# Offset-sampled convolution, normalization and generated depthwise taps over eight images

A Trainium2 kernel in raw Bass, and a series of changes to it. Each change is traced through the code, then its result is given.

The kernel walks 96 chunks, twelve for each of eight images, with one instruction stream per engine. The sync queue loads `xv`, makes partition-shifted copies of rows (`sr` into `sh`, `yr` into `yh`) and stores the output; TensorE runs the offset, deform, depthwise and small statistics matmuls into the PSUM tensors `z`, `dc`, `dw` and `sm`; ScalarE evacuates them; VectorE samples neighbours into `sr`; gpsimd computes norms, pads and weights and adds the residual by DMA. `sr` holds three chunk slots with even image columns in 0 to 95, odd ones in 97 to 192 and pads in 96 and 193. Semaphores carry every cross-engine order: `sampled`, `s_pads` and `s_sh` around the shifts, `dcn_mm` and `y_done` around deform, `small` and `small_rd` around the statistics bank `sm`.

## The inputs

The reference program's inputs, by name, type and shape:

~~~text
x: float32 [8, 32, 192, 192]
L0_conv_w_off: float32 [64, 32, 3, 3]
L0_conv_b_off: float32 [64]
L0_conv_w_dcn: float32 [32, 32, 3, 3]
L0_conv_b_dcn: float32 [32]
L1_conv_w1: float32 [32, 64]
L1_conv_b1: float32 [64]
L1_conv_w2: float32 [64, 288]
L1_conv_b2: float32 [288]
~~~

## The kernel

This version passes the check below. Parts that the changes do not touch are left out, as marked.

~~~python
from contextlib import ExitStack
import numpy as np
import concourse.bass as bass
from concourse import mybir
F32 = mybir.dt.float32
BF16 = mybir.dt.bfloat16
U16 = mybir.dt.uint16
ALU = mybir.AluOpType
ACT = mybir.ActivationFunctionType
P = 128
C = 32
G = P // C
B, H, W = 8, 192, 192
HW = H * W
WP = W + 2
NB = 4
CHUNKS = H // (G * NB)
TOTAL = B * CHUNKS
HALF = NB // 2
N = NB * W
BLOCKS = H // G
HID = 64
EPS = 1e-5
CNT = HW // G
STILES = 8
SW = HW // G // STILES
XS, SS, YS, HS = 3, 3, 17, 4
ABOVE, MID, BELOW = 0, 1, 2
BANK = 512
Q = 2
CQ = C // Q
PAIRS = W // 2
PW = PAIRS + 2
OW = PAIRS + 1
DCN_STEP = 3
DW_STEP = 19
LAST = TOTAL - 1
TAIL = TOTAL - DW_STEP
TAPS = Q * 2 * 2 * 2
K_AVG, K_EYE, K_CEN = slice(0, P), slice(P, P + CQ), slice(P + CQ, P + CQ + TAPS)
K_SIGN = slice(P + CQ + TAPS, P + CQ + TAPS + 1)
K_ALL = P + CQ + TAPS + 1
SUMS, M_REL, M_SQ, V_ALL, V_EPS = slice(0, 2), *(slice(i, i + 1) for i in range(2, 6))
C_XM, C_OB, C_DB, C_YM, C_HID, C_TAP, C_WB = 0, 2, 4, 6, 8, 9, 9 + TAPS
BANDS = [(g, o) for o in range(2) for g in range(G) if 0 <= g - o <= 2]
LOADED, LOADED_LATE = 16 * 6, 16 * 5
X_STEPS, Y_STEPS = 7, 11
LERPS = 7
PADDED = 4
def x_dmas(n):
    return 3 + (n % CHUNKS in (0, CHUNKS - 1))
def s_dmas(n):
    return 2 + (n % CHUNKS % SS == 0) + 2 * (n % CHUNKS == CHUNKS - 1)
def r_dmas(n):
    return 1
def h_dmas(n):
    return 3 if n % CHUNKS == CHUNKS - 1 or n % YS == YS - 1 else 2
def ring(n, slots, dmas):
    return 16 * sum(dmas(m) for m in range(n % slots, n + 1, slots))
EDGES = 4
STAGED = -(-STILES * SW // (Q * PW))
def y_rows(b):
    return sum(2 + (CHUNKS * m % YS > (CHUNKS * m + CHUNKS - 1) % YS) for m in range(b))
def pads_set(n):
    b, j = divmod(n, CHUNKS)
    return PADDED * b + (min(j, 2) + 1 if j < CHUNKS - 1 else PADDED)
def split_cols(first):
    at = first // 2 if first % 2 else PAIRS + first // 2
    return slice(at, at + PAIRS)
def small_order():
    order = [("xm", 0), ("ob", 0)]
    for b in range(B + 1):
        if b:
            order += [("ym", b - 1), ("hid", b - 1), ("tap", b - 1), ("wb", b - 1)]
        if b + 1 < B:
            order += [("xm", b + 1), ("ob", b + 1)]
    return {key: i for i, key in enumerate(order)}
SMALL = small_order()
def block_kernel(nc, x, planes, w_off, b_off, w_dcn, b_dcn, w1, b1, w2, b2, consts, xr, w_edge, pivots, w1x, out):
    with ExitStack() as ctx:
        def sb(name, shape, dt=F32):
            return ctx.enter_context(nc.sbuf_tensor(name, shape, dt))
        def sem(name):
            return ctx.enter_context(nc.semaphore(name))
# ... lines 85 to 149 left out
        z = ctx.enter_context(nc.psum_tensor("z", [P, 2, 2, BANK], F32))
        dc = ctx.enter_context(nc.psum_tensor("dc", [P, Q, BANK], F32))
        dw = ctx.enter_context(nc.psum_tensor("dw", [P, BANK], F32))
        sm = ctx.enter_context(nc.psum_tensor("sm", [P, BANK], F32))
# ... lines 154 to 204 left out
        lines = x.rearrange("b h c w -> b (h c) w")
        def blocks_of(b, first, count):
            return lines[b, first:first + P * count, :].rearrange("(k p) w -> p k w", p=P)
        def wait(eng, s, value):
            if value > 0:
                eng.wait_ge(s, value)
        def first_tile(t, i):
            return t[:].rearrange("p k q w -> p (k q w)")[:, SW * i:SW * (i + 1)]
        def s_at(n):
            return n % SS * NB
        def y_at(n):
            return n % YS * NB
        def h_at(n):
            return n % HS * NB
        def late(n):
            if n == LAST:
                spare = nb[0][:].rearrange("p v k w -> p (v k w)")[:, 0:NB * Q * PW]
                return spare.rearrange("p (k q w) -> p k q w", q=Q, w=PW)
            return yh[:, h_at(n):h_at(n) + NB]
        def dw_bank(c, q):
            return z[:, (c - TAIL) % 2, q, 0:NB * OW] if c >= TAIL else dw[:, 0:NB * OW]
        @block.sync
        def _(sp):
            def x_load(n):
                b, j = divmod(n, CHUNKS)
                k = j * NB
                wait(sp, x_free, n - XS + 1)
                v, done = xv[n % XS], x_in[n % XS]
                for view in range(3):
                    line, k0, k1 = P * k + C * (view - 1), 0, NB
                    if j == 0 and view == ABOVE:
                        sp.dma_start(v[C:P, view, 0, 1:W + 1], lines[b, 0:P - C, :]).then_inc(done, 16)
                        k0 = 1
                    if j == CHUNKS - 1 and view == BELOW:
                        sp.dma_start(v[0:P - C, view, NB - 1, 1:W + 1],
                                     lines[b, H * C - P + C:H * C, :]).then_inc(done, 16)
                        k1 = NB - 1
                    sp.dma_start(v[:, view, k0:k1, 1:W + 1],
                                 blocks_of(b, line + P * k0, k1 - k0)).then_inc(done, 16)
            def st_load(b, i):
                wait(sp, st_used, b * STILES + i - 1)
                if b == 1 and i == 0:
                    sp.wait_ge(first_sum, STILES)
                sp.dma_start(st[i % 2][:], planes[b, i]).then_inc(st_in[i % 2], 16)
            def s_shift(n):
                b, j = divmod(n, CHUNKS)
                k, done = s_at(n), s_sh[n % SS]
                sp.wait_ge(sampled, n + 1)
                sp.wait_ge(s_pads, SS * b + min(j + 1, SS))
                wait(sp, dcn_mm, 2 * (n - 2))
                lo, hi = slice(0, P // 2), slice(P // 2, P)
                sp.dma_start(sh[lo, k:k + NB, :], sr[hi, k:k + NB, :]).then_inc(done, 16)
                if j == 0:
                    sp.dma_start(se[hi, b % 2, :], sr[lo, k, :]).then_inc(se_in[b % 2], 16)
                    sp.dma_start(fe[2 * C:3 * C, b % 2, :], sr[0:C, k, :]).then_inc(done, 16)
                    sp.dma_start(sh[hi, k:k + NB - 1, :], sr[lo, k + 1:k + NB, :]).then_inc(done, 16)
                elif k == 0:
                    sp.dma_start(sh[hi, SS * NB - 1, :], sr[lo, 0, :]).then_inc(done, 16)
                    sp.dma_start(sh[hi, 0:NB - 1, :], sr[lo, 1:NB, :]).then_inc(done, 16)
                else:
                    sp.dma_start(sh[hi, k - 1:k + NB - 1, :], sr[lo, k:k + NB, :]).then_inc(done, 16)
                if j == CHUNKS - 1:
                    sp.wait_ge(se_in[b % 2], 16 * (b // 2 + 1))
                    sp.dma_start(sh[hi, k + NB - 1, :], se[hi, b % 2, :]).then_inc(done, 16)
                    sp.dma_start(fe[C:2 * C, b % 2, :], sr[P - C:P, k + NB - 1, :]).then_inc(done, 16)
            def y_shift(n):
                b, j = divmod(n, CHUNKS)
                k, to, done = y_at(n), late(n), y_end if n == LAST else y_sh[n % HS]
                lo, hi = slice(0, P // 2), slice(P // 2, P)
                if j == 0:
                    sp.wait_ge(y_row, y_rows(b + 1))
                    wait(sp, e_in[b % 2], EDGES * 16 * (b // 2))
                    sp.dma_start(yf[hi, b % 2], yr[lo, k]).then_inc(f_in[b % 2], 16)
                if n != LAST:
                    wait(sp, dw_mm, Q * (n - HS + 1))
                sp.dma_start(to[lo], yr[hi, k:k + NB]).then_inc(done, 16)
                if j == CHUNKS - 1:
                    sp.wait_ge(f_in[b % 2], 16 * (b // 2 + 1))
                    sp.dma_start(to[hi, 0:NB - 1], yr[lo, k + 1:k + NB]).then_inc(done, 16)
                    sp.dma_start(to[hi, NB - 1], yf[hi, b % 2]).then_inc(done, 16)
                elif n % YS == YS - 1:
                    sp.dma_start(to[hi, 0:NB - 1], yr[lo, k + 1:k + NB]).then_inc(done, 16)
                    sp.dma_start(to[hi, NB - 1], yr[lo, 0]).then_inc(done, 16)
                else:
                    sp.dma_start(to[hi], yr[lo, k + 1:k + NB + 1]).then_inc(done, 16)
            def store(n):
                b, j = divmod(n, CHUNKS)
                sp.wait_ge(o_done, 2 * (n + 1))
                sp.dma_start(out[b, :, NB * j:NB * j + NB], ot[n % 2][:]).then_inc(o_out[n % 2], 16)
# ... lines 294 to 296 left out
            x_load(0)
            x_load(1)
            for i in range(TOTAL):
                b, o = divmod(i, CHUNKS)
                if 0 <= i - DW_STEP - 1:
                    store(i - DW_STEP - 1)
                for n in (i - DW_STEP + 1, i - DW_STEP + 2):
                    if 0 <= n < TOTAL and (n % CHUNKS == 0) == (n == i - DW_STEP + 1):
                        y_shift(n)
                if i + 2 < TOTAL:
                    x_load(i + 2)
                if i:
                    s_shift(i - 1)
                if b + 1 < B and o < STILES:
                    st_load(b + 1, o)
            y_shift(TAIL + 2)
            store(TAIL - 1)
            y_shift(TAIL + 3)
            store(TAIL)
            s_shift(LAST)
            for n in range(TAIL + 4, TOTAL - CHUNKS):
                y_shift(n)
                store(n - 3)
            store(TOTAL - CHUNKS - 3)
            y_shift(TOTAL - CHUNKS)
            y_shift(LAST)
            for n in range(TOTAL - CHUNKS + 1, LAST):
                y_shift(n)
                store(n - 3)
            for n in range(LAST - 3, TOTAL):
                store(n)
            for s in range(2):
                sp.wait_ge(o_out[s], 16 * TOTAL // 2)
        @block.tensor
        def _(pe):
            halves = (slice(0, 2 * C), slice(2 * C, P))
            quarters = [slice(C * g, C * g + C) for g in range(G)]
            def conv(acc, weights, whole, moved):
                for kx in range(3):
                    for m, view in zip(halves, (whole, moved)):
                        last = nc.tensor.matmul(acc[m], weights[:, kx, :], view[:, :, kx:kx + W],
                                                start=kx == 0, stop=kx == 2)
                return last
            def offsets(n, i):
                b, j = divmod(n, CHUNKS)
                v = xv[n % XS]
                if i == 0:
                    pe.wait_ge(x_in[n % XS], ring(n, XS, x_dmas))
                    pe.wait_ge(pads, pads_set(n))
                    if j == 0:
                        pe.wait_ge(wo_ok, b + 1)
                wait(pe, z_read, 2 * (n - 1) + i + 1)
                for h in range(2):
                    k = slice(HALF * h, HALF * h + HALF)
                    last = conv(z[:, i, h, 0:HALF * W], wos[b % 2][:, i], v[:, ABOVE, k, :], v[:, BELOW, k, :])
                last.then_inc(off_mm, 1)
            def deform(n, q):
                b, j = divmod(n, CHUNKS)
                k = s_at(n)
                if q == 0:
                    if j == 0:
                        pe.wait_ge(wd_ok, b + 1)
                    pe.wait_ge(s_sh[n % SS], ring(n, SS, s_dmas))
                    if j < CHUNKS - 1:
                        pe.wait_ge(s_sh[(n + 1) % SS], ring(n + 1, SS, s_dmas))
                    else:
                        pe.wait_ge(h_pads, 2 * b + 2)
                        pe.wait_ge(we_ok, b + 1)
                wait(pe, y_done, Q * (n - 1) + q + 1)
                weights = wds[b % 2]
                whole, moved = sr[:, k:k + NB], sh[:, k:k + NB]
                for kx in range(3):
                    for r, view in enumerate((whole, moved)):
                        for h in range(2):
                            m = slice(C * (2 * r + h), C * (2 * r + h) + C)
                            cols = split_cols(kx + h)
                            first, final = kx == 0, kx == 2
                            final = final and (r == 0 or j < CHUNKS - 1)
                            last = nc.tensor.matmul(dc[m, q, 0:NB * PAIRS], weights[:, kx, q], view[:, :, cols],
                                                    start=first, stop=final)
                if j == CHUNKS - 1:
                    n3 = (NB - 1) * PAIRS
                    for kx in range(3):
                        for h in range(2):
                            m = slice(C * (2 + h), C * (2 + h) + C)
                            last = nc.tensor.matmul(dc[m, q, n3:n3 + PAIRS], wde[:, kx, q],
                                                    fe[:, b % 2, split_cols(kx + h)], start=False, stop=kx == 2)
                last.then_inc(dcn_mm, 1)
            def depthwise(n, q):
                b, j = divmod(n, CHUNKS)
                if q == 0:
                    if j == 0:
                        pe.wait_ge(wy_ok, b + 1)
                    if n == LAST:
                        pe.wait_ge(y_end, 16 * h_dmas(n))
                    else:
                        pe.wait_ge(y_sh[n % HS], ring(n, HS, h_dmas))
                    if j == CHUNKS - 1:
                        pe.wait_ge(e_in[b % 2], 16 * EDGES * (b // 2 + 1))
                if n < TAIL:
                    wait(pe, o_done, Q * n + q)
                elif n < TAIL + 2:
                    pe.wait_ge(z_read, 2 * LAST + n - TAIL + 1)
                else:
                    pe.wait_ge(o_done, Q * (n - 2) + q + 1)
                acc, k = dw_bank(n, q), y_at(n)
                for t in range(2):
                    for m, view in zip(halves, (yr[:, k:k + NB, q], late(n)[:, :, q])):
                        last = nc.tensor.matmul(acc[m], wy[b % 2][:, q, t], view[:, :, t:t + OW],
                                                start=t == 0, stop=t == 1)
                last.then_inc(dw_mm, 1)
            def small_turn(what, b):
                wait(pe, small_rd, SMALL[what, b])
            def average(what, b, col, src):
                small_turn(what, b)
                for m in quarters:
                    last = nc.tensor.matmul(sm[m, col:col + src.shape[1]], kc[:, K_AVG][:, m], src, start=True, stop=True)
                last.then_inc(small, 1)
            def x_mean(b):
                pe.wait_ge(x_tot, b + 1)
                average("xm", b, C_XM, xn[:, SUMS])
            def idle_products(count):
                for _ in range(count):
                    nc.tensor.matmul(z[:, 0, 0, 0:HALF * W], zero[:, 0:P], zero[:, 0:HALF * W], start=True, stop=True)
            def x_biases(b):
                pe.wait_ge(mr_ok, 2 * b + 1)
                small_turn("ob", b)
                mean = mr[b % 2][:]
                for i in range(2):
                    for g, m in enumerate(quarters):
                        half = slice(C * (g % 2), C * (g % 2) + C)
                        nc.tensor.matmul(sm[m, C_OB + i:C_OB + i + 1], wo_sum[:, i, half], mean, start=True, stop=True)
                for q in range(Q):
                    for m in quarters:
                        last = nc.tensor.matmul(sm[m, C_DB + q:C_DB + q + 1], wd_sum[:, q], mean,
                                                start=True, stop=True)
                last.then_inc(small, 1)
            def y_means(b):
                pe.wait_ge(y_tot, b + 1)
                average("ym", b, C_YM, yn[:, 0:2])
            def hidden(b):
                pe.wait_ge(y_step, Y_STEPS * b + 8)
                if b == 0:
                    pe.wait_ge(loaded_late, LOADED_LATE)
                small_turn("hid", b)
                for m in quarters:
                    for q in range(Q):
                        nc.tensor.matmul(sm[m, C_HID:C_HID + 1], w1r[:, q, m], pooled[:, q:q + 1],
                                         start=q == 0, stop=False)
                    last = nc.tensor.matmul(sm[m, C_HID:C_HID + 1], w1xr[:, m], pooled_x[:], start=False, stop=True)
                last.then_inc(small, 1)
            def taps(b):
                small_turn("tap", b)
                for t in range(TAPS // 2):
                    for m in quarters:
                        last = nc.tensor.matmul(sm[m, C_TAP + t:C_TAP + TAPS:TAPS // 2], w2r[:, t, m], hid[:],
                                                start=True, stop=True)
                last.then_inc(small, 1)
            def y_bias(b):
                pe.wait_ge(wy_ok, b + 1)
                small_turn("wb", b)
                for q in range(Q):
                    for t in range(2):
                        for g, m in enumerate(quarters):
                            half = slice(C * (g % 2), C * (g % 2) + C)
                            last = nc.tensor.matmul(sm[m, C_WB + q:C_WB + q + 1], wy[b % 2][:, q, t, half], my_neg[:],
                                                    start=t == 0, stop=t == 1)
                last.then_inc(small, 1)
            pe.wait_ge(cleared, 5)
            pe.wait_ge(first_in[STILES - 3], 16)
            idle_products(4)
            pe.wait_ge(loaded, LOADED)
            x_mean(0)
            idle_products(2)
            x_biases(0)
# ... lines 472 to 497 left out
            def depthwise_both(n):
                for q in range(Q):
                    depthwise(n, q)
            def deform_both(n):
                for q in range(Q):
                    deform(n, q)
# ... lines 504 to 520 left out
        def _(act):
            def offset(n, i):
                b, j = divmod(n, CHUNKS)
                s = n % 2
                d = (du, dv)[i][s]
                act.wait_ge(off_mm, 2 * n + i + 1)
                wait(act, sampled, n - 1)
                nc.scalar.activation(d[:].rearrange("p (h k) w -> p h (k w)", h=2),
                                     z[:, i, :, 0:HALF * W], ACT.Tanh, bias=ob[b % 2][:, i:i + 1], scale=0.5)\
                    .then_inc(z_read, 1)
                act.wait_ge(z_read, 2 * n + i + 1)
            def side(n, i):
                s = n % 2
                nc.scalar.activation((mu, mv)[i][s][:], (du, dv)[i][s][:], ACT.Relu, scale=-1.0)\
                    .then_inc(prepped, 1)
                if i == 1 and n % CHUNKS in (0, CHUNKS - 1):
                    mirror_row(n)
            def size(n, i):
                d = (du, dv)[i][n % 2]
                nc.scalar.activation(d[:], d[:], ACT.Abs, scale=0.5).then_inc(prepped, 1)
            def sides(n):
                s, v = n % 2, xv[n % XS]
                act.wait_ge(x_in[n % XS], ring(n, XS, x_dmas))
                act.wait_ge(pads, pads_set(n))
                wait(act, sampled, n - 1)
                nc.scalar.activation(nb[s][:, :, :, 1:W], v[:, :, :, 1:W], ACT.Copy)
                nc.scalar.activation(nb[s][:, :, :, 0:1], v[:, :, :, 2:3], ACT.Copy).then_inc(sided, 1)
            def mirror_row(n):
                top = n % CHUNKS == 0
                q, k = (slice(0, C), 0) if top else (slice(P - C, P), NB - 1)
                act.wait_ge(prepped, 4 * n + 3)
                kw = dict(func=ACT.Identity, bias=half[q]) if top else dict(func=ACT.Copy)
                nc.scalar.activation(out=mv[n % 2][q, k, :], in_=zero[q, 0:W], **kw).then_inc(mirror, 1)
            def finish(n, h):
                act.wait_ge(dw_mm, 2 * n + h + 1)
                if h == 0:
                    wait(act, o_out[n % 2], 16 * (n // 2))
                nc.scalar.activation(ot[n % 2][:, :, h], dw_bank(n, h).rearrange("p (k w) -> p k w", w=OW),
                                     ACT.Identity, bias=wb[:, h:h + 1]).then_inc(o_done, 1)
            def x_sums(b, i):
                s = i % 2
                act.wait_ge(st_in[s], (b - 1) * (16 * STILES // 2) + 16 * (i // 2 + 1))
                nc.scalar.activation(st[s][:], st[s][:], ACT.Identity, bias=npiv[:, b:b + 1],
                                     accum_out=xs1[:, i:i + 1]).then_inc(centred, 1)
                act.wait_ge(centred, (b - 1) * STILES + i + 1)
                nc.scalar.activation(st[s][:], st[s][:], ACT.Square,
                                     accum_out=xs2[:, i:i + 1]).then_inc(st_used, 1)
            def evacuate(n):
                b, j = divmod(n, CHUNKS)
                k = y_at(n)
                wait(act, dw_mm, Q * (n - YS + 1))
                if n >= YS:
                    act.wait_ge(y_sh[(n - YS) % HS], ring(n - YS, HS, h_dmas))
                for q in range(Q):
                    act.wait_ge(dcn_mm, Q * n + q + 1)
                    nc.scalar.activation(yr[:, k:k + NB, q, 1:PAIRS + 1],
                                         dc[:, q, 0:NB * PAIRS].rearrange("p (k w) -> p k w", w=PAIRS),
                                         ACT.Identity, bias=db[b % 2][:, q:q + 1],
                                         accum_out=ys1[b % 2][:, q, j:j + 1]).then_inc(y_done, 1)
            def y_square(n):
                b, j = divmod(n, CHUNKS)
                k = y_at(n)
                act.wait_ge(r_in[n % YS], ring(n, YS, r_dmas))
                wait(act, y_sq, n)
                nc.scalar.activation(junk[:].rearrange("p (k q w) -> p k q w", q=Q, w=PAIRS),
                                     yr[:, k:k + NB, :, 1:PAIRS + 1], ACT.Square, bias=nmx[b % 2][:], accum_out=ys2[b % 2][:, j:j + 1])\
                    .then_inc(y_sq, 1)
            def totals(first, second, to_first, to_second, signal):
                nc.scalar.activation(first, first, ACT.Identity, scale=1.0 / CNT, accum_out=to_first)
                nc.scalar.activation(second, second, ACT.Identity, scale=1.0 / CNT,
                                     accum_out=to_second).then_inc(signal, 1)
            def x_totals(b):
                act.wait_ge(st_used, (b + 1) * STILES)
                totals(xs1[:], xs2[:], xn[:, 0:1], xn[:, 1:2], x_tot)
            def y_totals(b):
                act.wait_ge(y_sq, (b + 1) * CHUNKS)
                sums = ys1[b % 2]
                nc.scalar.activation(yj[:, 0:Q], sums[:], ACT.Identity, scale=1.0 / CNT, accum_out=yn[:, 0:1])
                for q in range(Q):
                    nc.scalar.activation(yj[:, Q + q], sums[:, q], ACT.Identity, scale=Q / CNT,
                                         accum_out=ymq[:, q:q + 1])
                nc.scalar.activation(ys2[b % 2][:], ys2[b % 2][:], ACT.Identity, scale=1.0 / CNT,
                                     accum_out=yn[:, 1:2]).then_inc(y_tot, 1)
            def read(what, b, dst, src, func=ACT.Identity, **kw):
                act.wait_ge(small, SMALL[what, b] + 1)
                nc.scalar.activation(dst, src, func, **kw).then_inc(small_rd, 1)
            def hidden_read(b):
                act.wait_ge(small, SMALL["hid", b] + 1)
                for half_of, m in enumerate((slice(0, HID), slice(HID, P))):
                    last = nc.scalar.activation(hid[m, half_of:half_of + 1], sm[m, C_HID:C_HID + 1], ACT.Relu,
                                                bias=b1c[m], scale=1.0 / (2 * G))
                last.then_inc(small_rd, 1)
            def off_bias(b):
                act.wait_ge(small, SMALL["ob", b] + 1)
                nc.scalar.activation(ob[b % 2][:, 0:1], sm[:, C_OB:C_OB + 1], ACT.Identity, bias=bo[:, 0:1],
                                     scale=0.5)
                nc.scalar.activation(ob[b % 2][:, 1:2], sm[:, C_OB + 1:C_OB + 2], ACT.Identity,
                                     bias=bo[:, 1:2], scale=0.5)
                for q in range(Q):
                    last = nc.scalar.activation(db[b % 2][:, q:q + 1], sm[:, C_DB + q:C_DB + q + 1], ACT.Identity,
                                                bias=bd[:, q:q + 1])
                last.then_inc(small_rd, 1)
                act.wait_ge(small_rd, SMALL["ob", b] + 1)
# ... lines 624 to 676 left out
            def finish_both(n):
                for q in range(Q):
                    finish(n, q)
# ... lines 680 to 704 left out
        def _(dve):
            def select(n):
# ... lines 707 to 716 left out
                if j in (0, CHUNKS - 1):
                    dve.wait_ge(mirror, 2 * b + 1 + (j > 0))
                dve.wait_ge(lerp, at + 1)
                nc.vector.copy_predicated(v[:, ABOVE, :, 1:W + 1], m1, v[:, BELOW, :, 1:W + 1]).then_inc(lerp, 1)
                nc.vector.copy_predicated(q[:, ABOVE], m1, q[:, BELOW]).then_inc(lerp, 1)
            def blend(n):
                s, v, q, k = n % 2, xv[n % XS], nb[n % 2], s_at(n)
                at = n * LERPS
                two, own = q[:, ABOVE:MID + 1], v[:, ABOVE:MID + 1, :, 1:W + 1]
                u2 = du[s][:].unsqueeze(1).to_broadcast([P, 2, NB, W])
                dve.wait_ge(lerp, at + 3)
                nc.vector.tensor_tensor(two, two, own, ALU.subtract).then_inc(lerp, 1)
                dve.wait_ge(lerp, at + 4)
                dve.wait_ge(prepped, 4 * n + 4)
                nc.vector.tensor_tensor(two, two, u2, ALU.mult).then_inc(lerp, 1)
                dve.wait_ge(lerp, at + 5)
                nc.vector.tensor_tensor(two, two, own, ALU.add).then_inc(x_free, 1)
                dve.wait_ge(x_free, n + 1)
                nc.vector.tensor_tensor(q[:, ABOVE], q[:, ABOVE], q[:, MID], ALU.subtract).then_inc(lerp, 1)
                dve.wait_ge(lerp, at + 6)
                nc.vector.tensor_tensor(q[:, ABOVE], q[:, ABOVE], dv[s][:], ALU.mult).then_inc(lerp, 1)
                wait(dve, dcn_mm, 2 * (n - 2))
                if n >= SS:
                    dve.wait_ge(s_sh[n % SS], ring(n - SS, SS, s_dmas))
                dve.wait_ge(lerp, at + 7)
                by_parity = sr[:, k:k + NB].rearrange("p k (e w) -> p k e w", e=2)[:, :, :, 0:PAIRS]
                side, own = (q[:, view].rearrange("p k (w e) -> p k e w", e=2) for view in (ABOVE, MID))
                nc.vector.tensor_tensor(by_parity, side, own, ALU.add).then_inc(sampled, 1)
            dve.wait_ge(cleared, 5)
            dve.wait_ge(piv, 1)
            for i in range(STILES):
                dve.wait_ge(first_in[i], 16)
                wait(dve, first_sum, i)
                nc.vector.scalar_tensor_tensor(
                    out=st[0][:], in0=first_tile(yr, i), scalar=npiv[:, 0:1],
                    in1=zero[:, 0:1].to_broadcast([P, SW]), op0=ALU.add, op1=ALU.add,
                    accum_out=xs1[:, i:i + 1]).then_inc(first_sum, 1)
# ... lines 754 to 764 left out
            dve.wait_ge(x_step, X_STEPS)
            nc.vector.tensor_scalar(wos[0][:], wo[:], rx[:], None, ALU.mult).then_inc(wo_ok, 1)
            for i in range(TOTAL):
                select(i)
                blend(i)
        @block.gpsimd
        def _(pool):
            ts, tt = nc.gpsimd.tensor_scalar, nc.gpsimd.tensor_tensor
            def x_norm(b):
                at = b * X_STEPS
                mean = mvx[:, 0:1]
                pool.wait_ge(small_rd, SMALL["xm", b] + 1)
                tt(mx[b % 2][:], mean, npiv[:, b:b + 1], ALU.subtract).then_inc(x_step, 1)
                tt(nmx[b % 2][:], npiv[:, b:b + 1], mean, ALU.subtract).then_inc(x_step, 1)
                tt(xn[:, M_SQ], mean, mean, ALU.mult).then_inc(x_step, 1)
                pool.wait_ge(x_step, at + 3)
                tt(xn[:, V_ALL], mvx[:, 1:2], xn[:, M_SQ], ALU.subtract).then_inc(x_step, 1)
                pool.wait_ge(x_step, at + 4)
                ts(xn[:, V_EPS], xn[:, V_ALL], EPS, None, ALU.add).then_inc(x_step, 1)
                pool.wait_ge(x_step, at + 5)
                tt(rx[:], xn[:, V_EPS], half[:], ALU.pow).then_inc(x_step, 1)
                tt(xdev[b % 2][:], xn[:, 0:1], mean, ALU.subtract).then_inc(x_step, 1)
                pool.wait_ge(x_step, at + 7)
            def x_weights(b):
                tt(mr[b % 2][:], nmx[b % 2][:], rx[:], ALU.mult).then_inc(mr_ok, 1)
                tt(rxs[:], kc[:, K_SIGN], rx[:], ALU.mult).then_inc(mr_ok, 1)
                if b >= 2:
                    pool.wait_ge(off_mm, 2 * CHUNKS * (b - 1))
                if b:
                    ts(wos[b % 2][:], wo[:], rx[:], None, ALU.mult).then_inc(wo_ok, 1)
                if b >= 2:
                    pool.wait_ge(dcn_mm, 2 * CHUNKS * (b - 1))
                ts(wds[b % 2][:], wd[:], rx[:], None, ALU.mult).then_inc(wd_ok, 1)
            def edge_weights(b):
                wait(pool, dcn_mm, Q * CHUNKS * b)
                pool.wait_ge(mr_ok, 2 * b + 2)
                ts(wde[:], wdc[:], rxs[:], None, ALU.mult).then_inc(we_ok, 1)
                pool.wait_ge(we_ok, b + 1)
            def set_pads(n):
                b, j = divmod(n, CHUNKS)
                v, m = xv[n % XS], mx[b % 2]
                wait(pool, off_mm, 2 * (n - XS + 1))
                if j in (0, CHUNKS - 1):
                    wait(pool, x_free, n - XS + 1)
                    if j > 0 and b + 1 < B:
                        pool.wait_ge(x_step, X_STEPS * (b + 2))
                    elif j > 0:
                        pool.wait_ge(wy_ok, b)
                    q, view, k = (slice(0, C), ABOVE, 0) if j == 0 else (slice(P - C, P), BELOW, NB - 1)
                    ts(v[q, view, k, 1:W + 1], zero[q, 0:W], m[q], None, ALU.add).then_inc(x_row, 1)
                    pool.wait_ge(x_row, 2 * b + (1 if j == 0 else 2))
                if j == CHUNKS - 1:
                    pool.sem_inc(pads, 1)
                    return
                for view in (ABOVE, BELOW):
                    last = ts(v[:, view, :, 0:WP:WP - 1],
                              zero[:, 0:2 * NB].rearrange("p (k e) -> p k e", e=2), m[:], None, ALU.add)
                last.then_inc(pads, 1)
            def set_s_pads(n):
                b = n // CHUNKS
                k = s_at(n)
                wait(pool, dcn_mm, 2 * (n - SS + 1))
                ts(sr[:, k:k + NB, PAIRS:WP:OW], zero[:, 0:2 * NB].rearrange("p (k e) -> p k e", e=2),
                   mx[b % 2][:], None, ALU.add).then_inc(s_pads, 1)
            def set_edges(b):
                if b >= 2:
                    pool.wait_ge(dcn_mm, Q * CHUNKS * (b - 1))
                pool.wait_ge(pads, pads_set(CHUNKS * b + 2))
                for at, q in enumerate((slice(0, C), slice(P - C, P))):
                    ts(fe[q, b % 2, :], zero[q, 0:WP], mx[b % 2][q], None, ALU.add).then_inc(h_pads, 1)
                    pool.wait_ge(h_pads, 2 * b + at + 1)
            def y_norm(b):
                at = b * Y_STEPS
                pool.wait_ge(small_rd, SMALL["ym", b] + 1)
                tt(my[:], mvy[:, 0:1], mx[b % 2][:], ALU.add).then_inc(y_step, 1)
                tt(yn[:, M_SQ], mvy[:, 0:1], mvy[:, 0:1], ALU.mult).then_inc(y_step, 1)
                pool.wait_ge(y_step, at + 2)
                tt(yn[:, V_ALL], mvy[:, 1:2], yn[:, M_SQ], ALU.subtract).then_inc(y_step, 1)
                pool.wait_ge(y_step, at + 3)
                ts(yn[:, V_EPS], yn[:, V_ALL], EPS, None, ALU.add).then_inc(y_step, 1)
                pool.wait_ge(y_step, at + 4)
                tt(ry[:], yn[:, V_EPS], half[:], ALU.pow).then_inc(y_step, 1)
                tt(pooled[:], ymq[:], mvy[:, 0:1].to_broadcast([P, Q]), ALU.subtract).then_inc(y_step, 1)
                pool.wait_ge(y_step, at + 6)
                ts(pooled[:], pooled[:], ry[:], None, ALU.mult).then_inc(y_step, 1)
                ts(pooled_x[:], xdev[b % 2][:], ry[:], float(Q), ALU.mult, ALU.mult).then_inc(y_step, 1)
                ts(my_neg[:], my[:], -1.0, None, ALU.mult)
            def set_y_pads(b):
                first, last = CHUNKS * b, CHUNKS * b + CHUNKS - 1
                runs = [(y_at(first), y_at(last) + NB)]
                if y_at(last) < y_at(first):
                    runs = [(y_at(first), YS * NB), (0, y_at(last) + NB)]
                for k0, k1 in runs:
                    ts(yr[:, k0:k1, :, 0:PW:PW - 1].rearrange("p k q e -> p (k q) e"),
                       zero[:, 0:2 * Q * (k1 - k0)].rearrange("p (k e) -> p k e", e=2),
                       my[:], None, ALU.add).then_inc(y_row, 1)
                wait(pool, e_in[b % 2], 16 * EDGES * (b // 2))
                ts(ypad[b % 2][:].rearrange("p q w -> p (q w)"), zero[:, 0:Q * PW], my[:], None,
                   ALU.add).then_inc(y_row, 1)
            def set_y_edges(b):
                n = CHUNKS * b + CHUNKS - 1
                k, to = y_at(n) + NB - 1, late(n)
                pool.wait_ge(y_row, y_rows(b + 1))
                if n == LAST:
                    pool.wait_ge(y_end, 16 * h_dmas(n))
                else:
                    pool.wait_ge(y_sh[n % HS], ring(n, HS, h_dmas))
                for p0 in (P - 3 * CQ, P - CQ):
                    pool.dma_start(yr[p0:p0 + CQ, k], ypad[b % 2][p0:p0 + CQ]).then_inc(e_in[b % 2], 16)
                for p0 in (0, C):
                    pool.dma_start(to[p0:p0 + CQ, NB - 1], ypad[b % 2][p0:p0 + CQ]).then_inc(e_in[b % 2], 16)
            def y_weights(b):
                at = b * Y_STEPS
                pool.wait_ge(small_rd, SMALL["tap", b] + 1)
                tt(tap[:], tapr[:], b2r[:], ALU.add).then_inc(y_step, 1)
                pool.wait_ge(y_step, at + 9)
                ts(tap[:], tap[:], ry[:], None, ALU.mult).then_inc(y_step, 1)
                pool.wait_ge(y_step, at + 10)
                tt(tap[:], tap[:], kc[:, K_CEN], ALU.add).then_inc(y_step, 1)
                pool.wait_ge(y_step, at + 11)
                if b >= 2:
                    pool.wait_ge(dw_mm, 2 * CHUNKS * (b - 1))
                tt(wy[b % 2][:].rearrange("p q t (s c) -> p (q t s) c", c=CQ),
                   kc[:, K_EYE].unsqueeze(1).to_broadcast([P, TAPS, CQ]),
                   tap[:].unsqueeze(2).to_broadcast([P, TAPS, CQ]), ALU.mult).then_inc(wy_ok, 1)
            def add_residual(n):
                b, j = divmod(n, CHUNKS)
                k = y_at(n)
                pool.wait_ge(y_done, Q * (n + 1))
                pool.dma_start(yr[:, k:k + NB], xr[b, j], accum_op=ALU.add).then_inc(r_in[n % YS], 16)
            nc.gpsimd.memset(zero[:], 0.0).then_inc(cleared, 1)
            nc.gpsimd.memset(half[:], -0.5).then_inc(cleared, 1)
            nc.gpsimd.memset(hid[:], 0.0).then_inc(cleared, 1)
            nc.gpsimd.memset(yr[:].rearrange("p k q w -> p (k q w)")[:, STILES * SW:STAGED * Q * PW], 0.0).then_inc(cleared, 1)
            nc.gpsimd.memset(yr[:, STAGED:, :, 0:PW:PW - 1].rearrange("p k q e -> p (k q) e"), 0.0).then_inc(cleared, 1)
            for t, a in ((kc, consts), (wo, w_off), (bo, b_off), (wd, w_dcn), (bd, b_dcn), (wdc, w_edge)):
                pool.dma_start(t[:], a).then_inc(loaded, 16)
            pool.wait_ge(pv_in, 16)
            ts(npiv[:], pv[:], -1.0, None, ALU.mult).then_inc(piv, 1)
            pool.wait_ge(cleared, 5)
            pool.wait_ge(loaded, LOADED)
            tt(wo_sum[:], wo[:, :, 0], wo[:, :, 1], ALU.add).then_inc(w_sums, 1)
            tt(wd_sum[:], wd[:, 0], wd[:, 1], ALU.add).then_inc(w_sums, 1)
            pool.wait_ge(w_sums, 2)
            tt(wo_sum[:], wo_sum[:], wo[:, :, 2], ALU.add).then_inc(w_sums, 1)
            tt(wd_sum[:], wd_sum[:], wd[:, 2], ALU.add).then_inc(w_sums, 1)
            pool.wait_ge(w_sums, 4)
            x_norm(0)
            x_weights(0)
            pool.wait_ge(pads, 1)
            for i in range(TOTAL):
                b, o = divmod(i, CHUNKS)
                if i > DCN_STEP:
                    add_residual(i - DCN_STEP - 1)
                if o == 0:
                    if b == 0:
                        set_pads(i + 1)
                    set_pads(i + 2)
                if o == 0:
                    set_edges(b)
                if o < SS:
                    set_s_pads(i)
                if i == 0:
                    for t, a in ((w1r, w1), (w1xr, w1x), (b1c, b1), (w2r, w2), (b2r, b2)):
# ... lines 929 to 937 left out
                    edge_weights(b)
                if b + 1 < B and o == 10:
                    x_norm(b + 1)
                if o == 10:
                    set_pads(i + 1)
                if b + 1 < B and o == 11:
                    set_pads(i + 1)
                    x_weights(b + 1)
                    set_pads(i + 2)
            for n in range(LAST - DCN_STEP, TOTAL):
                add_residual(n)
            set_y_edges(B - 2)
            y_norm(B - 1)
            set_y_pads(B - 1)
            y_weights(B - 1)
            set_y_edges(B - 1)
def finish_out(got):
    got = np.asarray(got).reshape(B, 2, 2, 2, CQ, BLOCKS, Q, OW)
    image = np.empty((B, CQ, Q, BLOCKS, 2, 2, PAIRS, 2), got.dtype)
    for h in range(2):
        image[..., h] = got[:, :, 1 - h, ..., h:h + PAIRS].transpose(0, 3, 5, 4, 1, 2, 6)
    return np.roll(image.reshape(B, C, H, W), 2, axis=2)
def kernel(x, L0_conv_w_off, L0_conv_b_off, L0_conv_w_dcn, L0_conv_b_dcn, L1_conv_w1, L1_conv_b1,
# ... lines 961 to 972 left out
    def bands(taps):
        full = np.zeros((G, *taps.shape[1:-1], 2, C), taps.dtype)
        for g, o in BANDS:
            full[g, ..., o, :] = taps[g - o]
        return full.reshape(P, *taps.shape[2:-1], 2 * C)
# ... lines 978 to 997 left out
    arrays = {
# ... lines 999 to 1001 left out
        "b_off": asc(np.tile(asc(L0_conv_b_off).reshape(C, 2)[order], (G, 1))),
        "w_dcn": asc(w_dcn.reshape(P, 3, 2, Q, CQ).transpose(0, 1, 3, 2, 4)).reshape(P, 3, Q, C),
        "b_dcn": asc(asc(L0_conv_b_dcn).reshape(CQ, Q)[pc]),
        "w1": asc(np.tile(asc(L1_conv_w1).reshape(CQ, Q, HID)[pc], (1, 1, 2))),
        "b1": asc(np.tile(asc(L1_conv_b1), 2)).reshape(P, 1),
# ... lines 1007 to 1011 left out
        "pivots": asc(np.tile(np.asarray(x)[:, ::Q, 0, 0].T, (P // CQ, 1))),
        "w1x": asc(np.tile(asc(L1_conv_w1).reshape(CQ, Q, HID)[pc, po], (1, 2))),
# ... lines 1014 to 1016 left out
    args = [nc.dram_tensor(name, a.shape, mybir.dt.from_np(a.dtype), kind="ExternalInput").ap()
            for name, a in maps.items()]
    out = nc.dram_tensor("out", (B, P, BLOCKS, Q, OW), F32, kind="ExternalOutput").ap()
# ... lines 1020 to 1023 left out
~~~

## The check

Each version is built for the chip and then run in the instruction-level simulator with its race detector on. The run must end, and the outputs must be finite and agree with the reference within bounds. A version can fail by a data race (a PSUM bank conflict among them), a semaphore race, a deadlock, NaN or inf, wrong values, a read of memory that it has not written, or a refusal by the build. The simulator fills memory that was never written with NaN and refuses most reads of bytes that still belong to an earlier tile.

## Change 1, to the kernel above

~~~diff
--- before.py
+++ after.py
@@ -423,12 +423,11 @@
                 small_turn("ob", b)
                 mean = mr[b % 2][:]
                 for i in range(2):
-                    for g, m in enumerate(quarters):
-                        half = slice(C * (g % 2), C * (g % 2) + C)
-                        nc.tensor.matmul(sm[m, C_OB + i:C_OB + i + 1], wo_sum[:, i, half], mean, start=True, stop=True)
+                    for m in halves:
+                        nc.tensor.matmul(sm[m, C_OB + i:C_OB + i + 1], wo_sum[:, i], mean, start=True, stop=True)
                 for q in range(Q):
-                    for m in quarters:
-                        last = nc.tensor.matmul(sm[m, C_DB + q:C_DB + q + 1], wd_sum[:, q], mean,
+                    for g in range(G):
+                        last = nc.tensor.matmul(sm[C * g:C * g + C, C_DB + q:C_DB + q + 1], wd_sum[:, q], mean,
                                                 start=True, stop=True)
                 last.then_inc(small, 1)
             def y_means(b):
@@ -439,12 +438,10 @@
                 if b == 0:
                     pe.wait_ge(loaded_late, LOADED_LATE)
                 small_turn("hid", b)
-                for m in quarters:
-                    for q in range(Q):
-                        nc.tensor.matmul(sm[m, C_HID:C_HID + 1], w1r[:, q, m], pooled[:, q:q + 1],
-                                         start=q == 0, stop=False)
-                    last = nc.tensor.matmul(sm[m, C_HID:C_HID + 1], w1xr[:, m], pooled_x[:], start=False, stop=True)
-                last.then_inc(small, 1)
+                for q in range(Q):
+                    nc.tensor.matmul(sm[:, C_HID:C_HID + 1], w1r[:, q], pooled[:, q:q + 1], start=q == 0, stop=False)
+                nc.tensor.matmul(sm[:, C_HID:C_HID + 1], w1xr[:], pooled_x[:], start=False, stop=True)\
+                    .then_inc(small, 1)
             def taps(b):
                 small_turn("tap", b)
                 for t in range(TAPS // 2):
~~~

The change widens the offset-bias matmuls in x_biases to 64 output partitions and the matmuls in hidden to all 128, with the q loop outermost. Two things are to be checked: whether the columns of wo_sum[:, i] match the partitions of each half of sm, and whether the C_HID accumulation starts exactly once in every quadrant before its other products are added.

`conv` multiplies `weights[:, kx, :]` into `acc[m]` with `m` from `halves`, so the last axis of `wos`, of `wo` and of `wo_sum` has 64 columns. The old `half` gave columns 0:32 to quarters 0 and 2 and columns 32:64 to quarters 1 and 3. `wo_sum[:, i]` lays columns 0 to 63 in order on partitions 0:64 and again on 64:128, which is the same assignment. The `wd_sum` loop only spells out the quarter slice.

`w1` is tiled by (1, 1, 2) and `w1x` by (1, 2) from HID = 64, so `w1r[:, q]` and `w1xr[:]` have 128 columns. The q = 0 matmul starts on all 128 partitions; by the Trainium skill, page "PSUM — Partial Sum Buffer", it clears the bank's bits in all four quadrants and sets those of its column. The q = 1 and `pooled_x` products follow in TensorE's program order with `start=False` and add. Every quadrant gets one start and two additions, in the old order. The last matmul raises `small` once.

Verdict: it passes the check.

Result: the version passed the check.

## Change 2, on top of change 1

~~~diff
--- before.py
+++ after.py
@@ -64,9 +64,6 @@
 def pads_set(n):
     b, j = divmod(n, CHUNKS)
     return PADDED * b + (min(j, 2) + 1 if j < CHUNKS - 1 else PADDED)
-def split_cols(first):
-    at = first // 2 if first % 2 else PAIRS + first // 2
-    return slice(at, at + PAIRS)
 def small_order():
     order = [("xm", 0), ("ob", 0)]
     for b in range(B + 1):
@@ -303,10 +300,10 @@
                 for n in (i - DW_STEP + 1, i - DW_STEP + 2):
                     if 0 <= n < TOTAL and (n % CHUNKS == 0) == (n == i - DW_STEP + 1):
                         y_shift(n)
+                if i:
+                    s_shift(i - 1)
                 if i + 2 < TOTAL:
                     x_load(i + 2)
-                if i:
-                    s_shift(i - 1)
                 if b + 1 < B and o < STILES:
                     st_load(b + 1, o)
             y_shift(TAIL + 2)
@@ -330,7 +327,6 @@
         @block.tensor
         def _(pe):
             halves = (slice(0, 2 * C), slice(2 * C, P))
-            quarters = [slice(C * g, C * g + C) for g in range(G)]
             def conv(acc, weights, whole, moved):
                 for kx in range(3):
                     for m, view in zip(halves, (whole, moved)):
@@ -369,7 +365,7 @@
                     for r, view in enumerate((whole, moved)):
                         for h in range(2):
                             m = slice(C * (2 * r + h), C * (2 * r + h) + C)
-                            cols = split_cols(kx + h)
+                            cols = slice(kx + h, kx + h + W - 1, 2)
                             first, final = kx == 0, kx == 2
                             final = final and (r == 0 or j < CHUNKS - 1)
                             last = nc.tensor.matmul(dc[m, q, 0:NB * PAIRS], weights[:, kx, q], view[:, :, cols],
@@ -380,7 +376,7 @@
                         for h in range(2):
                             m = slice(C * (2 + h), C * (2 + h) + C)
                             last = nc.tensor.matmul(dc[m, q, n3:n3 + PAIRS], wde[:, kx, q],
-                                                    fe[:, b % 2, split_cols(kx + h)], start=False, stop=kx == 2)
+                                                    fe[:, b % 2, kx + h:kx + h + W - 1:2], start=False, stop=kx == 2)
                 last.then_inc(dcn_mm, 1)
             def depthwise(n, q):
                 b, j = divmod(n, CHUNKS)
@@ -409,9 +405,8 @@
                 wait(pe, small_rd, SMALL[what, b])
             def average(what, b, col, src):
                 small_turn(what, b)
-                for m in quarters:
-                    last = nc.tensor.matmul(sm[m, col:col + src.shape[1]], kc[:, K_AVG][:, m], src, start=True, stop=True)
-                last.then_inc(small, 1)
+                nc.tensor.matmul(sm[:, col:col + src.shape[1]], kc[:, K_AVG], src, start=True, stop=True)\
+                    .then_inc(small, 1)
             def x_mean(b):
                 pe.wait_ge(x_tot, b + 1)
                 average("xm", b, C_XM, xn[:, SUMS])
@@ -445,18 +440,16 @@
             def taps(b):
                 small_turn("tap", b)
                 for t in range(TAPS // 2):
-                    for m in quarters:
-                        last = nc.tensor.matmul(sm[m, C_TAP + t:C_TAP + TAPS:TAPS // 2], w2r[:, t, m], hid[:],
-                                                start=True, stop=True)
+                    last = nc.tensor.matmul(sm[:, C_TAP + t:C_TAP + TAPS:TAPS // 2], w2r[:, t, :], hid[:],
+                                            start=True, stop=True)
                 last.then_inc(small, 1)
             def y_bias(b):
                 pe.wait_ge(wy_ok, b + 1)
                 small_turn("wb", b)
                 for q in range(Q):
                     for t in range(2):
-                        for g, m in enumerate(quarters):
-                            half = slice(C * (g % 2), C * (g % 2) + C)
-                            last = nc.tensor.matmul(sm[m, C_WB + q:C_WB + q + 1], wy[b % 2][:, q, t, half], my_neg[:],
+                        for m in halves:
+                            last = nc.tensor.matmul(sm[m, C_WB + q:C_WB + q + 1], wy[b % 2][:, q, t], my_neg[:],
                                                     start=t == 0, stop=t == 1)
                 last.then_inc(small, 1)
             pe.wait_ge(cleared, 5)
@@ -736,9 +729,8 @@
                 if n >= SS:
                     dve.wait_ge(s_sh[n % SS], ring(n - SS, SS, s_dmas))
                 dve.wait_ge(lerp, at + 7)
-                by_parity = sr[:, k:k + NB].rearrange("p k (e w) -> p k e w", e=2)[:, :, :, 0:PAIRS]
-                side, own = (q[:, view].rearrange("p k (w e) -> p k e w", e=2) for view in (ABOVE, MID))
-                nc.vector.tensor_tensor(by_parity, side, own, ALU.add).then_inc(sampled, 1)
+                nc.vector.tensor_tensor(sr[:, k:k + NB, 1:W + 1], q[:, ABOVE], q[:, MID], ALU.add)\
+                    .then_inc(sampled, 1)
             dve.wait_ge(cleared, 5)
             dve.wait_ge(piv, 1)
             for i in range(STILES):
@@ -884,6 +876,27 @@
                 tt(wy[b % 2][:].rearrange("p q t (s c) -> p (q t s) c", c=CQ),
                    kc[:, K_EYE].unsqueeze(1).to_broadcast([P, TAPS, CQ]),
                    tap[:].unsqueeze(2).to_broadcast([P, TAPS, CQ]), ALU.mult).then_inc(wy_ok, 1)
+            def s_shift(n):
+                b, j = divmod(n, CHUNKS)
+                k, done = s_at(n), s_sh[n % SS]
+                pool.wait_ge(sampled, n + 1)
+                pool.wait_ge(s_pads, SS * b + min(j + 1, SS))
+                wait(pool, dcn_mm, 2 * (n - 2))
+                lo, hi = slice(0, P // 2), slice(P // 2, P)
+                pool.dma_start(sh[lo, k:k + NB, :], sr[hi, k:k + NB, :]).then_inc(done, 16)
+                if j == 0:
+                    pool.dma_start(se[hi, b % 2, :], sr[lo, k, :]).then_inc(se_in[b % 2], 16)
+                    pool.dma_start(fe[2 * C:3 * C, b % 2, :], sr[0:C, k, :]).then_inc(done, 16)
+                    pool.dma_start(sh[hi, k:k + NB - 1, :], sr[lo, k + 1:k + NB, :]).then_inc(done, 16)
+                elif k == 0:
+                    pool.dma_start(sh[hi, SS * NB - 1, :], sr[lo, 0, :]).then_inc(done, 16)
+                    pool.dma_start(sh[hi, 0:NB - 1, :], sr[lo, 1:NB, :]).then_inc(done, 16)
+                else:
+                    pool.dma_start(sh[hi, k - 1:k + NB - 1, :], sr[lo, k:k + NB, :]).then_inc(done, 16)
+                if j == CHUNKS - 1:
+                    pool.wait_ge(se_in[b % 2], 16 * (b // 2 + 1))
+                    pool.dma_start(sh[hi, k + NB - 1, :], se[hi, b % 2, :]).then_inc(done, 16)
+                    pool.dma_start(fe[C:2 * C, b % 2, :], sr[P - C:P, k + NB - 1, :]).then_inc(done, 16)
             def add_residual(n):
                 b, j = divmod(n, CHUNKS)
                 k = y_at(n)
~~~

The change stores sr in plain column order, reads sr, sh and fe with step two, widens the small matmuls, moves the sync s_shift before x_load and defines an s_shift under gpsimd. Two things are to be checked: whether blend and set_s_pads together write each column of sr that deform reads with its proper value, and whether the sync s_shift's waits can be met before x_load(i + 2).

`blend` now writes `sr[:, k:k + NB, 1:W + 1]`, columns 1 to 192. `set_s_pads` keeps `PAIRS:WP:OW`, columns 96 and 193, so column 96 has two writers. The waits in `blend(0)` are on `lerp` and `x_free`, which DVE raises itself, and on ACT's `prepped`; the `dcn_mm` and `s_sh` waits are skipped at n = 0. `s_pads` is waited for by the sync `s_shift`, not by `blend`. The final add of `blend(0)` and the Pool write of `set_s_pads(0)` meet unordered in rows 0 to 3, and column 96 may keep image column 95 or the pad.

A second fault: neither writes column 0, where the slice for `kx + h` = 0 begins. `s_shift(0)` would be the first to copy it, but waits for `sampled` 1 and `s_pads` 1, raised by the two racing writes themselves, so the race is met first.

The sync `s_shift(i - 1)` needs `blend(i - 1)` and `deform(i - 4)`. Chunk i - 1 was loaded three iterations earlier or ahead of the loop, so `x_load(i + 2)` is not needed. The diff never calls the gpsimd `s_shift`. The two writes of `sr` remain a data race.

Verdict: it fails with a data race.

Result: the version failed with a data race.

~~~text
RaceCondition: Single-core race (core 0)
WRITE(sr) without proper synchronization with prior op WRITE(sr) which is Pool instruction #38, but this WRITE is only synchronized with Pool instructions through #29.
Prior Instruction I-14196 :  PL TensorScalarPtr wait:S[h_pads]>=2 out=[dt.float32@sr_set+96:[[2328, 128], [97, 8]]] in=[dt.float32@zero_set:[[388, 128], [1, 8]], dt.float32@mx0_set:[[1, 128], [1, 1]]] op0=AluOpType.add reverse0=False op1=AluOpType.bypass reverse1=False apply_transpose=False is_tensor_scalar_addr=False is_scalar_tensor_tensor=False is_tensor_tensor_scan=False negate_second_output=False  update:S[s_pads]++1
[cut]
~~~

## Change 3, to the kernel above

~~~diff
--- before.py
+++ after.py
@@ -303,17 +303,16 @@
                 for n in (i - DW_STEP + 1, i - DW_STEP + 2):
                     if 0 <= n < TOTAL and (n % CHUNKS == 0) == (n == i - DW_STEP + 1):
                         y_shift(n)
+                if i:
+                    s_shift(i - 1)
                 if i + 2 < TOTAL:
                     x_load(i + 2)
-                if i:
-                    s_shift(i - 1)
                 if b + 1 < B and o < STILES:
                     st_load(b + 1, o)
             y_shift(TAIL + 2)
             store(TAIL - 1)
             y_shift(TAIL + 3)
             store(TAIL)
-            s_shift(LAST)
             for n in range(TAIL + 4, TOTAL - CHUNKS):
                 y_shift(n)
                 store(n - 3)
@@ -887,6 +886,27 @@
                 tt(wy[b % 2][:].rearrange("p q t (s c) -> p (q t s) c", c=CQ),
                    kc[:, K_EYE].unsqueeze(1).to_broadcast([P, TAPS, CQ]),
                    tap[:].unsqueeze(2).to_broadcast([P, TAPS, CQ]), ALU.mult).then_inc(wy_ok, 1)
+            def s_shift(n):
+                b, j = divmod(n, CHUNKS)
+                k, done = s_at(n), s_sh[n % SS]
+                pool.wait_ge(sampled, n + 1)
+                pool.wait_ge(s_pads, SS * b + min(j + 1, SS))
+                wait(pool, dcn_mm, 2 * (n - 2))
+                lo, hi = slice(0, P // 2), slice(P // 2, P)
+                pool.dma_start(sh[lo, k:k + NB, :], sr[hi, k:k + NB, :]).then_inc(done, 16)
+                if j == 0:
+                    pool.dma_start(se[hi, b % 2, :], sr[lo, k, :]).then_inc(se_in[b % 2], 16)
+                    pool.dma_start(fe[2 * C:3 * C, b % 2, :], sr[0:C, k, :]).then_inc(done, 16)
+                    pool.dma_start(sh[hi, k:k + NB - 1, :], sr[lo, k + 1:k + NB, :]).then_inc(done, 16)
+                elif k == 0:
+                    pool.dma_start(sh[hi, SS * NB - 1, :], sr[lo, 0, :]).then_inc(done, 16)
+                    pool.dma_start(sh[hi, 0:NB - 1, :], sr[lo, 1:NB, :]).then_inc(done, 16)
+                else:
+                    pool.dma_start(sh[hi, k - 1:k + NB - 1, :], sr[lo, k:k + NB, :]).then_inc(done, 16)
+                if j == CHUNKS - 1:
+                    pool.wait_ge(se_in[b % 2], 16 * (b // 2 + 1))
+                    pool.dma_start(sh[hi, k + NB - 1, :], se[hi, b % 2, :]).then_inc(done, 16)
+                    pool.dma_start(fe[C:2 * C, b % 2, :], sr[P - C:P, k + NB - 1, :]).then_inc(done, 16)
             def add_residual(n):
                 b, j = divmod(n, CHUNKS)
                 k = y_at(n)
@@ -916,6 +936,8 @@
                 b, o = divmod(i, CHUNKS)
                 if i > DCN_STEP:
                     add_residual(i - DCN_STEP - 1)
+                if i:
+                    s_shift(i - 1)
                 if o == 0:
                     if b == 0:
                         set_pads(i + 1)
@@ -944,7 +966,9 @@
                     set_pads(i + 1)
                     x_weights(b + 1)
                     set_pads(i + 2)
-            for n in range(LAST - DCN_STEP, TOTAL):
+            add_residual(LAST - DCN_STEP)
+            s_shift(LAST)
+            for n in range(LAST - DCN_STEP + 1, TOTAL):
                 add_residual(n)
             set_y_edges(B - 2)
             y_norm(B - 1)
~~~

The change defines s_shift under gpsimd and calls it there for every chunk, moves the sync loop's s_shift call before x_load, and drops the sync call for LAST. Two things are to be checked: whether s_sh receives for each chunk exactly the completions that ring counts with s_dmas, and whether the gpsimd s_shift waits depend on no later gpsimd instruction.

The sync loop still holds `if i:` and `s_shift(i - 1)`, now above `x_load(i + 2)`, and the gpsimd loop gains the same two lines. Chunks 0 to 94 are shifted on both queues; only LAST is shifted once. `s_dmas(0)` is 3, so `ring` counts 48 for chunk 0, while `s_sh[0]` receives 96. Both shifts of chunk 0 wait for `sampled` 1 and `s_pads` 1, and skip the `dcn_mm` wait. Each then writes `sh[lo, 0:4, :]` without waiting on `s_sh[0]`. The Trainium skill, page "DMA: Bandwidth & Descriptors", gives a completion semaphore as the only order between DMAs, so the two writes are unordered.

The bytes are equal, but the count harms a chip too: `deform(2)` takes `s_sh[0]` at 96 as chunk 3's shift, and chunk 0 alone reaches it.

On gpsimd, `sampled` comes from DVE, `dcn_mm` from PE, and `s_pads` 1 from `set_s_pads(0)` one iteration earlier. None needs a later gpsimd instruction, so both queues do reach the copy into `sh`, and it is a data race.

Verdict: it fails with a data race.

Result: the version failed with a data race.

~~~text
RaceCondition: Single-core race (core 0)
WRITE(sh) without proper synchronization with prior op WRITE(sh) that updates s_sh0 to 16, but this WRITE only waited on s_sh0 >= 0. Both are SDMA packets (numbered per (queue, engine) ring, over the whole run, in the order their producers registered them): prior is packets on HWDGE queue of SP (qSPDynamicHW) engines 0,1,2,3,4,5,6,7,8,9,10,11,12,13,14,15 (#20 on engine 0); current is packets on SWDGE queue 0 (qPoolDynamic) engines 0,1,2,3,4,5,6,7,8,9,10,11,12,13,14,15 (#11 on engine 0): different DMA queues, and nothing but a waited semaphore orders packets across queues. Remedy: wait the earl [cut]
[cut]
~~~

## Change 4, on top of change 1

~~~diff
--- before.py
+++ after.py
@@ -64,9 +64,6 @@
 def pads_set(n):
     b, j = divmod(n, CHUNKS)
     return PADDED * b + (min(j, 2) + 1 if j < CHUNKS - 1 else PADDED)
-def split_cols(first):
-    at = first // 2 if first % 2 else PAIRS + first // 2
-    return slice(at, at + PAIRS)
 def small_order():
     order = [("xm", 0), ("ob", 0)]
     for b in range(B + 1):
@@ -303,10 +300,10 @@
                 for n in (i - DW_STEP + 1, i - DW_STEP + 2):
                     if 0 <= n < TOTAL and (n % CHUNKS == 0) == (n == i - DW_STEP + 1):
                         y_shift(n)
+                if i:
+                    s_shift(i - 1)
                 if i + 2 < TOTAL:
                     x_load(i + 2)
-                if i:
-                    s_shift(i - 1)
                 if b + 1 < B and o < STILES:
                     st_load(b + 1, o)
             y_shift(TAIL + 2)
@@ -330,7 +327,6 @@
         @block.tensor
         def _(pe):
             halves = (slice(0, 2 * C), slice(2 * C, P))
-            quarters = [slice(C * g, C * g + C) for g in range(G)]
             def conv(acc, weights, whole, moved):
                 for kx in range(3):
                     for m, view in zip(halves, (whole, moved)):
@@ -369,7 +365,7 @@
                     for r, view in enumerate((whole, moved)):
                         for h in range(2):
                             m = slice(C * (2 * r + h), C * (2 * r + h) + C)
-                            cols = split_cols(kx + h)
+                            cols = slice(kx + h, kx + h + W - 1, 2)
                             first, final = kx == 0, kx == 2
                             final = final and (r == 0 or j < CHUNKS - 1)
                             last = nc.tensor.matmul(dc[m, q, 0:NB * PAIRS], weights[:, kx, q], view[:, :, cols],
@@ -380,7 +376,7 @@
                         for h in range(2):
                             m = slice(C * (2 + h), C * (2 + h) + C)
                             last = nc.tensor.matmul(dc[m, q, n3:n3 + PAIRS], wde[:, kx, q],
-                                                    fe[:, b % 2, split_cols(kx + h)], start=False, stop=kx == 2)
+                                                    fe[:, b % 2, kx + h:kx + h + W - 1:2], start=False, stop=kx == 2)
                 last.then_inc(dcn_mm, 1)
             def depthwise(n, q):
                 b, j = divmod(n, CHUNKS)
@@ -409,9 +405,8 @@
                 wait(pe, small_rd, SMALL[what, b])
             def average(what, b, col, src):
                 small_turn(what, b)
-                for m in quarters:
-                    last = nc.tensor.matmul(sm[m, col:col + src.shape[1]], kc[:, K_AVG][:, m], src, start=True, stop=True)
-                last.then_inc(small, 1)
+                nc.tensor.matmul(sm[:, col:col + src.shape[1]], kc[:, K_AVG], src, start=True, stop=True)\
+                    .then_inc(small, 1)
             def x_mean(b):
                 pe.wait_ge(x_tot, b + 1)
                 average("xm", b, C_XM, xn[:, SUMS])
@@ -445,18 +440,16 @@
             def taps(b):
                 small_turn("tap", b)
                 for t in range(TAPS // 2):
-                    for m in quarters:
-                        last = nc.tensor.matmul(sm[m, C_TAP + t:C_TAP + TAPS:TAPS // 2], w2r[:, t, m], hid[:],
-                                                start=True, stop=True)
+                    last = nc.tensor.matmul(sm[:, C_TAP + t:C_TAP + TAPS:TAPS // 2], w2r[:, t, :], hid[:],
+                                            start=True, stop=True)
                 last.then_inc(small, 1)
             def y_bias(b):
                 pe.wait_ge(wy_ok, b + 1)
                 small_turn("wb", b)
                 for q in range(Q):
                     for t in range(2):
-                        for g, m in enumerate(quarters):
-                            half = slice(C * (g % 2), C * (g % 2) + C)
-                            last = nc.tensor.matmul(sm[m, C_WB + q:C_WB + q + 1], wy[b % 2][:, q, t, half], my_neg[:],
+                        for m in halves:
+                            last = nc.tensor.matmul(sm[m, C_WB + q:C_WB + q + 1], wy[b % 2][:, q, t], my_neg[:],
                                                     start=t == 0, stop=t == 1)
                 last.then_inc(small, 1)
             pe.wait_ge(cleared, 5)
@@ -736,9 +729,8 @@
                 if n >= SS:
                     dve.wait_ge(s_sh[n % SS], ring(n - SS, SS, s_dmas))
                 dve.wait_ge(lerp, at + 7)
-                by_parity = sr[:, k:k + NB].rearrange("p k (e w) -> p k e w", e=2)[:, :, :, 0:PAIRS]
-                side, own = (q[:, view].rearrange("p k (w e) -> p k e w", e=2) for view in (ABOVE, MID))
-                nc.vector.tensor_tensor(by_parity, side, own, ALU.add).then_inc(sampled, 1)
+                nc.vector.tensor_tensor(sr[:, k:k + NB, 1:W + 1], q[:, ABOVE], q[:, MID], ALU.add)\
+                    .then_inc(sampled, 1)
             dve.wait_ge(cleared, 5)
             dve.wait_ge(piv, 1)
             for i in range(STILES):
@@ -821,7 +813,7 @@
                 b = n // CHUNKS
                 k = s_at(n)
                 wait(pool, dcn_mm, 2 * (n - SS + 1))
-                ts(sr[:, k:k + NB, PAIRS:WP:OW], zero[:, 0:2 * NB].rearrange("p (k e) -> p k e", e=2),
+                ts(sr[:, k:k + NB, 0:WP:WP - 1], zero[:, 0:2 * NB].rearrange("p (k e) -> p k e", e=2),
                    mx[b % 2][:], None, ALU.add).then_inc(s_pads, 1)
             def set_edges(b):
                 if b >= 2:
~~~

The change stores sr in plain column order with pads at columns 0 and WP - 1, reads sr, sh and fe with step two, widens the small matmuls and moves s_shift before x_load. Two things are to be checked: whether the sync s_shift's waits can be met before x_load(i + 2) is issued, and whether blend and set_s_pads place every column where deform's strided slices expect it.

In iteration i, `s_shift(i - 1)` waits for `sampled` i from `blend(i - 1)` and `dcn_mm` 2(i - 3) from `deform(i - 4)`. Chunk i - 1 was loaded by iteration i - 3, and `deform(i - 4)` needs shifts up to chunk i - 3, issued in iteration i - 2. The users of chunk i + 2 already stand behind `sampled` i: `offsets(i + 2)` needs `z_read` from `offset(i + 1)`, which waits for it, and `sides(i + 2)` waits for i + 1. `blend(i - 1)` itself waits for that `dcn_mm` before it raises `sampled` i, so issuing `x_load(i + 2)` later closes no circle.

`blend` puts image column c at c + 1, columns 1 to 192; `0:WP:WP - 1` is columns 0 and 193. The writers are disjoint, and `s_shift` waits for both before copying whole rows into `sh` and `fe`. The slices take 96 columns from `kx + h`, ending at 193 or below; element w is padded column 2w + h + kx.

`kc[:, K_AVG]` has 128 columns and `wy[b % 2][:, q, t]` has 64, matching their outputs. Each half's start clears only its own two quadrants, so the t = 1 products add.

Verdict: it passes the check.

Result: the version passed the check.

## Change 5, to the kernel above

~~~diff
--- before.py
+++ after.py
@@ -380,7 +380,7 @@
                         for h in range(2):
                             m = slice(C * (2 + h), C * (2 + h) + C)
                             last = nc.tensor.matmul(dc[m, q, n3:n3 + PAIRS], wde[:, kx, q],
-                                                    fe[:, b % 2, split_cols(kx + h)], start=False, stop=kx == 2)
+                                                    fe[:, b % 2, kx + h:kx + h + W - 1:2], start=False, stop=kx == 2)
                 last.then_inc(dcn_mm, 1)
             def depthwise(n, q):
                 b, j = divmod(n, CHUNKS)
~~~

The change replaces split_cols with a step-two slice for the fe operand of deform's edge matmuls. Two things are to be checked: whether the step-two slice yields PAIRS columns within the WP columns of fe for every kx + h, and whether the column order in which s_shift copies rows of sr into fe is the order that this slice reads.

The slice `kx + h:kx + h + W - 1:2` spans 191 columns and yields 96, which is PAIRS. `kx + h` runs from 0 to 3, so the largest index is 3 + 190 = 193 = WP - 1. The operand stays inside `fe` and fits `dc[m, q, n3:n3 + PAIRS]`.

`blend` writes through `by_parity`: even image columns go to 0 to 95 of `sr`, odd ones to 97 to 192, and `set_s_pads` fills 96 and 193. `s_shift` copies whole rows of `sr` into `fe` partitions 32:64 and 64:96 without reordering. These partitions of `fe` are therefore in parity order.

For `kx + h` = 1, output w needs image column 2w, which lies at column w. The new slice reads column 1 + 2w: w = 0 gets image column 2 in place of 0, and w = 48 reads column 97, image column 1, in place of 96. For `kx + h` = 0, w = 0 gets image column 0 in place of the left pad. In the last chunk of every image the `wde` products thus add unrelated, finite pixels to `dc`, and `evacuate` carries them into `yr`: the output values are wrong.

Verdict: it gives wrong values.

Result: the version gave wrong values.

~~~text
output 0 (8, 32, 192, 192): relative error 4.953e-02 (under 2e-2 is asked for); farthest at (0, 28, 191, 116): 5.18986177444458 for 2.1353964805603027
~~~
